# A change to a kernel

A Trainium2 kernel in raw Bass. Each change is traced through the code before it is run; then its result is given, and at the end why.

## The inputs

From the reference program:

~~~python
kernel_name = 'mk_flamingo_gated_d2_seqx_r4_f47b0b'
~~~

The reference program's inputs, by name, type and shape:

~~~text
x: float32 [8, 256, 256]
ctx_1024: float32 [8, 77, 256]
g_xattn: float32 [2]
g_ffn: float32 [2]
L0_xattn_Wq: float32 [256, 256]
L0_xattn_Wk: float32 [256, 256]
L0_xattn_Wv: float32 [256, 256]
L0_xattn_Wo: float32 [256, 256]
L0_ffn_wg: float32 [256, 8]
L0_ffn_w1: float32 [8, 256, 1024]
L0_ffn_b1: float32 [8, 1024]
L0_ffn_w2: float32 [8, 1024, 256]
L0_ffn_b2: float32 [8, 256]
L1_xattn_Wq: float32 [256, 256]
L1_xattn_bq: float32 [256]
L1_xattn_Wk: float32 [256, 256]
L1_xattn_bk: float32 [256]
L1_xattn_Wv: float32 [256, 256]
L1_xattn_bv: float32 [256]
L1_xattn_Wo: float32 [256, 256]
L1_xattn_bo: float32 [256]
L1_ffn_clip_x: float32 [1]
L1_ffn_clip_down: float32 [1]
L1_ffn_w_gate: float32 [704, 256]
L1_ffn_w_up: float32 [704, 256]
L1_ffn_w_down: float32 [256, 704]
~~~

## The kernel

This version passes the check below. Parts that the changes do not touch are left out, as marked.

~~~python
from contextlib import ExitStack
import numpy as np
import concourse.bass as bass
from concourse import mybir
F32 = mybir.dt.float32
BF16 = mybir.dt.bfloat16
U32 = mybir.dt.uint32
ALU = mybir.AluOpType
ACT = mybir.ActivationFunctionType
AX_X = mybir.AxisListType.X
ABSMAX = bass.bass_isa.ReduceOp.absmax
P = 128
B, TQ, D = 8, 256, 256
TC = 77
H, DH = 16, 16
DK = D // P
NT = B * TQ // P
E, F = 8, 1024
FK = F // P
CAP = B * TQ // E
SLOTS = E * CAP
I = 704
IK = (I + P - 1) // P
TAIL = I - (IK - 1) * P
NB = 512
TOPK = 5
EPS = 1e-5
QMAX = 127.0
# ... lines 29 to 35 stand in the diff
KC = TCP // KB
NC = (H // HB) * KC
GROUPS = ((0, 4), (4, 8), (8, NC))
NG = len(GROUPS)
class Round:
    def __init__(self, i, off, count):
        self.i, self.off, self.count = i, off, count
        self.parity = off % 2
        self.static = isinstance(i, int)
        self.n = 2 * i + off if self.static else i * 2 + off
    def shift(self, k):
        return Round(self.i, self.off + k, self.count)
    @property
    def valid(self):
        return not self.static or 0 <= self.n < self.count
    @property
    def half(self):
        return self.i + self.off // 2
class Stage:
    def __init__(self, sem, per):
        self.sem, self.per = sem, per
    def at(self, r, step=None):
        return r.n * self.per + (self.per if step is None else step)
def rounds(eng, body, count, first, last, lo, hi):
    for n in range(first, 2 * lo):
        body(Round(0, n, count))
    with eng.Fori(lo, hi) as i:
        body(Round(i, 0, count))
        body(Round(i, 1, count))
    for n in range(2 * hi, last + 1):
        body(Round(0, n, count))
def build(nc, a, out):
    with ExitStack() as ctx:
        def sb(name, shape, dt=F32):
            return ctx.enter_context(nc.sbuf_tensor(name, shape, dt))
        def sem(name):
            return ctx.enter_context(nc.semaphore(name))
        def stage(name, per):
            return Stage(sem(name), per)
        def carve(base, shapes):
            at, out = 0, []
            for shape in shapes:
                size = int(np.prod(shape))
                axes = "abcde"[:len(shape)]
                v = base[:, at:at + size]
                if len(shape) > 1:
                    v = v.rearrange(f"p ({' '.join(axes)}) -> p {' '.join(axes)}", **dict(zip(axes, shape)))
                out.append(v)
                at += size
            assert at <= base.shape[1], (at, base.shape)
            return out
        pool = sb("pool", [P, 9 * 2048])
        (kbd, prob, probT, k0T, xnT, qT, ao, aoT, x2T, zeros, vblk, vpk) = carve(pool, [
            (2, DK, P // DH, TC),
            (2, H, TCP), (2, NC, P), (DK, B * TC), (DK, TQ), (2, DK, TQ), (2, D), (2, DK, P), (2, DK, P), (1024,),
            (2, NC, HB, DH + 1),
            (KC, B, 2, DH)])
        v0s, = carve(vblk[0:TC].rearrange("p u c h d -> p (u c h d)"), [(HB, B, 2, DH)])
        (hid, yex, kvf, yg, wdTw) = carve(pool, [
            (2, FK, CAP), (2, CAP // P, D),
            (2, B // 2, 2, 2, D),
            (NT, D),
            (IK * D // 2,)])
        wdT = wdTw.bitcast(BF16).rearrange("p (m d) -> p m d", m=IK)
        hT = pool[:, 0:IK * B * TQ].rearrange("p (m s) -> p m s", m=IK)
        wbuf = sb("wbuf", [P, 4 * DK * F])
        w1, w2 = carve(wbuf, [(2, DK, F), (2, FK, D)])
        (_, wtT, wf, of, oT) = carve(wbuf, [(4096,), (DK, P), (4, P), (2, DK, D), (2, DK, TQ)])
# ... lines 104 to 110 stand in the diff
        wgT = w0b[:, 0:DK * I].bitcast(BF16).rearrange("p (g k i) -> p g k i", g=2, k=DK)
        w1b = sb("w1b", [P, 4 * DK * D])
        w1a, = carve(w1b, [(4, DK, D)])
        xqT = w1b[:].bitcast(BF16).rearrange("p (k s) -> p k s", k=DK)
        x = sb("x", [P, NT, D])
        ctxT = sb("ctxT", [P, DK, B * TC])
        wg = sb("wg", [P, DK, E])
        ident = sb("ident", [P, P])
        identb = sb("identb", [P, P], BF16)
        onesf = sb("onesf", [P, P])
        onesb = sb("onesb", [P, P], BF16)
        trib = sb("trib", [P, P], BF16)
        headmask = sb("headmask", [P, P // DH])
        iota8 = sb("iota8", [P, E])
        iotaT = sb("iotaT", [P, TQ])
# ... lines 126 to 128 left out
        magicc = sb("magicc", [P, 1])
        nmagic = sb("nmagic", [P, 1])
# ... lines 131 to 137 left out
        dft = sb("dft", [P, DK, TQ])
        idft = sb("idft", [P, DK, TQ])
        corrm = sb("corrm", [P, 4, TQ])
# ... lines 141 to 163 left out
        seen = sb("seen", [P, 2, E], BF16)
# ... lines 165 to 184 left out
        nc0 = sb("nc0", [P, 1])
        cw = sb("cw", [P, TOPK])
        cs = sb("cs", [P, 1])
        cr = sb("cr", [P, 1])
        amax = sb("amax", [P, NT])
        am1 = sb("am1", [P, 1])
        am2 = sb("am2", [P, 1])
        sx = sb("sx", [P, 2])
        wnat = sb("wnat", [P, IK, D])
        wab = sb("wab", [P, IK])
        wrec = sb("wrec", [P, IK])
        wsc = sb("wsc", [P, 3, IK])
        wq0 = sb("wq0", [P, IK, D], BF16)
        hmaxs = sb("hmaxs", [P, IK * B * TQ // NB])
# ... lines 199 to 206 stand in the diff
        wqs = (wq0[:], as_wq(xn[:].rearrange("p u t d -> p (u t d)")), as_wq(xn2[:].rearrange("p u t d -> p (u t d)")))
        wqd = wqs[2].rearrange("p m d -> p (m d)")[:, 0:2 * I].rearrange("p (h i) -> p h i", h=2)
        wnd = wnat[:].rearrange("p m d -> p (m d)")[:, 0:2 * I].rearrange("p (h i) -> p h i", h=2)
        ps = ctx.enter_context(nc.psum_tensor("ps", [P, 8, 512], F32))
        vdram = nc.dram_tensor("values_by_head", [HB, TCP, B * 2 * DH], F32, kind="Internal").ap()
        disp = nc.dram_tensor("dispatched", [SLOTS, D], F32, kind="Internal").ap()
        yexp = nc.dram_tensor("expert_rows", [SLOTS, D], F32, kind="Internal").ap()
        ld = {n: sem("loaded_" + n) for n in (
            "x0", "x1", "w0k", "w0v", "w0qo", "w1a", "ctxT", "small", "b1", "bias", "dft", "idft", "corrm", "wdft", "wnat0", "wnat1", "wnat2")}
        ldw1 = [sem(f"loaded_w1_{u}") for u in range(2)]
        ldw2 = [sem(f"loaded_w2_{u}") for u in range(2)]
        ldb2 = [sem(f"loaded_b2_{u}") for u in range(2)]
        lddsp = [sem(f"loaded_dispatched_{u}") for u in range(2)]
        zeroed = sem("dispatched_zeroed")
# ... lines 221 to 226 left out
        consts = stage("consts_ready", 1)
        tan = stage("gates_tanh", 1)
        ln1, rs1, ap1 = stage("ln1_statistics", 4), stage("ln1_rstd", 4), stage("ln1", 2)
        kb, vb = stage("keys_block_diagonal", 1), stage("values_block_diagonal", 1)
        pV, eV = sem("values_product"), sem("values_copied")
        vpad, vst, vld, vones = sem("values_padded"), sem("values_stored"), sem("values_loaded"), sem("value_ones")
        pk0, ek0 = stage("k0T_product", 1), stage("k0T_copied", 1)
        pA, eA = stage("xT_q_product", 2), stage("xT_q_copied", 2)
        pS, ms, ex = stage("scores", 2), stage("scores_less_max", 4), stage("probabilities", 2)
        pPT, ePT, pAV = stage("prob_transposed", 2 * NG), stage("probT_copied", 2 * NG), stage("attended", 2)
        nv = stage("attended_normalised", 4)
        pOT, eOT, pWO, x1s = stage("ao_transposed", 2), stage("aoT_copied", 2), stage("ao_projected", 2), stage("x1", 2)
        ln2, rs2, ap2 = stage("ln2_statistics", 4), stage("ln2_rstd", 4), stage("ln2", 2)
        pX2, eX2, pLG = stage("x2_transposed", 1), stage("x2T_copied", 1), stage("router_logits", 1)
        ga, gx, pLOC, sl = stage("chosen", 9), stage("gate_exp", 2), stage("positions", 1), stage("slots_known", 6)
        bulk = sem("gates_and_slots")
        pD, eD = stage("dsp_transposed", 1), stage("dspT_copied", 1)
        pG1, gl, pG2, ye = stage("hidden_product", 4), stage("hidden_gelu", 8), stage("expert_product", 1), stage("expert_rows", 1)
        pKV, eKV = sem("kv_product"), [sem("keys_biased"), sem("values_biased")]
        pKF, eKF = sem("kv_spectrum"), sem("kv_spectrum_copied")
        x2s, ln3, rs3, ap3, x2b = stage("x2", 2), stage("ln3_statistics", 4), stage("ln3_rstd", 4), stage("ln3", 2), stage("x2_bias", 1)
        pXH, eXH, pQF, pr = stage("xn_spectrum", 1), stage("xn_spectrum_copied", 1), stage("q_spectrum", 1), stage("spectra_products", 1)
        eQF, pr2, sp = stage("q_spectrum_copied", 1), stage("crossed_products", 1), stage("products_summed", 1)
        pCO, tk, tx, pWT, eWT, pWF, eWF = (stage("correlation", 1), stage("delays", 16), stage("delays_exp", 1), stage("delays_transposed", 1),
                                          stage("delaysT_copied", 1), stage("delay_spectra", 1), stage("delay_spectra_copied", 1))
        uv = stage("rolled_parts_crossed", 1)
        uu, uf, pOI, eOI, pY, x3s = stage("rolled_parts", 1), stage("rolled_spectrum", 1), stage("rolled_time", 1), stage("rolled_copied", 1), stage("rolled_projected", 1), stage("x3", 1)
# ... lines 254 to 265 stand in the diff
        UNITS = [(j, u) for j in range(2) for u in range(B // 2)]
        def kv_unit(n):
            j, u = UNITS[n]
            freq = ((2, 3), (4, 5)) if j == 0 else ((4, 5), (2, 6))
            return j, u, n % 2, freq[n % 2]
        def bias_kv(eng, n):
            j, u, bank, _ = kv_unit(n)
            eng.wait_ge(pKV, n + 1)
            if n >= 2:
                eng.wait_ge(pKF, n - 1)
            eng.tensor_tensor(kv[:, n % 2].rearrange("p (b d) -> p b d", b=2), ps[0:TC, bank, :].rearrange("p (b d) -> p b d", b=2),
                              bkv[:, None, j * D:(j + 1) * D].broadcast_to([TC, 2, D]), ALU.add).then_inc(eKV[j], 1)
        def spectrum(r, j, m=slice(0, 2)):
            return kvf[:, j, r.half, m, r.parity, :]
        NQ = B * TQ // NB
        def batch_of(n, t):
            return Round(0, 2 * n + t, B)
# ... lines 283 to 286 left out
        def load_gu(eng, m):
            eng.dma_start(wnat[:, 0:IK - 1, :], a["wgu"][m, 0:P * (IK - 1), :].rearrange("(m p) d -> p m d", p=P)).then_inc(ld[f"wnat{m}"], 16)
            eng.dma_start(wnat[0:TAIL, IK - 1, :], a["wgu"][m, P * (IK - 1):I, :]).then_inc(ld[f"wnat{m}"], 16)
        @block.sync
        def _(sp):
# ... lines 292 to 322 left out
            for dst, src in ((bkv[:], a["bkv"].partition_broadcast(TC)), (bq[:], a["bq"]), (bo[:], a["bo"].partition_broadcast(P)), (dcrow[:], a["dcrow"])):
                sp.dma_start(dst, src).then_inc(ld["bias"], 16)
# ... lines 325 to 342 left out
            load_dsp(Round(0, 0, E))
            load_dsp(Round(0, 1, E))
            rounds(sp, body, E, 0, E - 2, 1, (E - 2) // 2)
            ov = out.rearrange("(b t p) d -> b p t d", t=2, p=P)
            def store(r):
                sp.wait_ge(fin.sem, fin.at(r))
                sp.dma_start(ov[r.n], x[:, bass.ds(r.n * 2, 2), :]).then_inc(outs, 16)
            rounds(sp, store, B, 0, B - 1, 0, B // 2)
            sp.wait_ge(outs, 16 * B)
        @block.gpsimd
        def _(gp):
# ... lines 354 to 363 left out
            const(gp.memset(magicc[:], MAGIC))
            const(gp.memset(nmagic[:], -MAGIC))
# ... lines 366 to 370 left out
            const(gp.iota(iotaT[:], [[1, TQ]], base=0, channel_multiplier=0, allow_small_or_imprecise_dtypes=True))
# ... lines 372 to 382 left out
            def scales_of(r, ln, rs, ap, m, v, o, nm, nr):
                gp.wait_ge(ln.sem, ln.at(r, 4))
                gp.tensor_tensor(nm[:], zeroc[:], m[:, :, 0], ALU.subtract).then_inc(rs.sem, 1)
                gp.tensor_tensor(v[:], m[:, :, 1], epsc[:], ALU.add).then_inc(rs.sem, 1)
# ... lines 387 to 391 left out
                gp.tensor_tensor(nr[:], nm[:], o[:], ALU.mult).then_inc(rs.sem, 1)
            def keys(r):
                if r.shift(-2).valid:
                    gp.wait_ge(pS.sem, pS.at(r.shift(-2)))
                for k in range(DK):
                    ins = gp.tensor_tensor(kbd[:, r.parity, k], k0T[:, k, None, bass.ds(r.n * TC, TC)].broadcast_to([P, P // DH, TC]),
                                           headmask[:, :, None].broadcast_to([P, P // DH, TC]), ALU.mult)
                ins.then_inc(kb.sem, 1)
            def values(r):
                if r.shift(-2).valid:
                    gp.wait_ge(pAV.sem, pAV.at(r.shift(-2)))
                for g in range(2):
                    ins = gp.tensor_tensor(vblk[:, r.parity, g * KC:(g + 1) * KC, :, 0:DH],
                                           vpk[:, :, r.n, g, None, :].broadcast_to([P, KC, HB, DH]),
                                           headmask[:, None, :, None].broadcast_to([P, KC, HB, DH]), ALU.mult)
                ins.then_inc(vb.sem, 1)
            def scatter(r):
                gp.wait_ge(sl.sem, sl.at(r))
                alone(gp)
                for t in range(2):
                    gp.indirect_dma_start(out=disp, out_offset=bass.IndirectOffsetOnAxis(ap=slots[:, r.parity, t:t + 1], axis=0),
                                          in_=xn2[:, r.parity, t, :], in_offset=None, bounds_check=SLOTS - 1,
                                          oob_is_err=False).then_inc(scat[r.parity][t], 16)
            scales_of(Round(0, 0, B), ln1, rs1, ap1, mv, vare, rstd, nmean, nmr)
            gp.wait_ge(ek0.sem, 4)
            keys(Round(0, 0, B))
            scales_of(Round(0, 1, B), ln1, rs1, ap1, mv, vare, rstd, nmean, nmr)
# ... lines 419 to 423 left out
            values(Round(0, 0, B))
# ... lines 425 to 437 left out
            rounds(gp, body, B, 0, B, 1, 3)
            gp.wait_ge(tan.sem, 2)
            gp.wait_ge(ld["bias"], 64)
            gp.tensor_scalar(bo[:], bo[:], gates4[:, 1:2], None, ALU.mult).then_inc(bosc, 1)
# ... lines 442 to 448 left out
            def gather(lo, hi):
                for t in range(lo, hi):
                    gp.indirect_dma_start(out=yg[:, t, :], out_offset=None, in_=yexp,
                                          in_offset=bass.IndirectOffsetOnAxis(ap=slotg[:, t:t + 1], axis=0)).then_inc(gath[t // 2], 16)
            def body3(r, tiles=None):
# ... lines 454 to 456 left out
                if c.valid:
# ... lines 458 to 462 left out
                    for m in range(2):
                        ins = gp.tensor_tensor(prod[:, c.parity, 2 + m], qs[:, c.parity, 1 - m], spectrum(c, 0, m), ALU.mult)
# ... lines 465 to 470 left out
            for n in range(len(gathers) - 1):
                body3(Round(0, n, B), gathers[n:n + 2])
            for n in range(len(gathers) - 1, B + 3):
                body3(Round(0, n, B))
            def add_bias(r):
                gp.wait_ge(ap3.sem, ap3.at(r))
                gp.tensor_tensor(x[:, bass.ds(r.n * 2, 2), :], x[:, bass.ds(r.n * 2, 2), :],
                                 bo[:, None, :].broadcast_to([P, 2, D]), ALU.add).then_inc(x2b.sem, 1)
            rounds(gp, add_bias, B, 0, B - 1, 0, B // 2)
            def crossed(r):
                if r.shift(-2).valid:
                    gp.wait_ge(uf.sem, uf.at(r.shift(-2)))
                for m in range(2):
                    ins = gp.tensor_tensor(u2[:, r.parity, m].rearrange("p (h d) -> p h d", h=H),
                                           spectrum(r, 1, 1 - m).rearrange("p (h d) -> p h d", h=H),
                                           wf[:, 2 + m, bass.ds(r.n * H, H)][:, :, None].broadcast_to([P, H, DH]), ALU.mult)
                ins.then_inc(uv.sem, 1)
            def body4(r):
                if r.static and r.n == 0:
                    gp.wait_ge(eKF, 2 * B)
                if r.shift(1).valid:
                    crossed(r.shift(1))
                if r.shift(-2).valid:
                    scales_of(r.shift(-2), ln4, rs4, ap4, mv2, vare2, rstd2, nmean2, nmr2)
            gp.wait_ge(eWF.sem, 1)
            rounds(gp, body4, B, -1, B + 1, 2, 3)
            gp.wait_ge(sc, 1)
            gp.partition_all_reduce(am2[:], am1[:], P, ABSMAX).then_inc(arx, 1)
            gp.wait_ge(sc, 4)
# ... lines 500 to 517 stand in the diff
            ring = (ps[:, 4], ps[:, 5])
            def mm(o, l, r, k, n):
                return pe.matmul(o, l, r, start=(k == 0), stop=(k == n - 1))
            def k0():
                pe.wait_ge(ld["ctxT"], 16)
                pe.wait_ge(ld["w0k"], 16)
                for c in range(DK):
                    for n in range(2):
                        cols = slice(n * B * TC // 2, (n + 1) * B * TC // 2)
                        for k in range(DK):
                            ins = mm(ps[:, 2 * c + n, 0:B * TC // 2], w0[:, 1, k, c * P:(c + 1) * P], ctxT[:, k, cols], k, DK)
                        ins.then_inc(pk0.sem, 1)
            def v0():
                pe.wait_ge(ld["w0v"], 16)
                for b in range(B):
                    for k in range(DK):
# ... lines 534 to 555 left out
            def turn_in(r):
# ... lines 557 to 560 left out
                for t in range(2):
                    for k in range(DK):
                        ins = pe.transpose(ring[1][:, k * TQ + t * P:k * TQ + (t + 1) * P], xn[:, r.parity, t, k * P:(k + 1) * P], ident[:])
                ins.then_inc(pA.sem, 1)
            def proj(r):
# ... lines 566 to 569 left out
                for c in range(DK):
                    for k in range(DK):
                        ins = mm(ring[0][:, c * TQ:(c + 1) * TQ], w0[:, 0, k, c * P:(c + 1) * P], xnT[:, k], k, DK)
# ... lines 573 to 712 left out
            rounds(pe, body, B, -1, B, 1, 3)
            pe.wait_ge(sl.sem, sl.at(Round(0, B - 1, B)))
# ... lines 715 to 755 left out
            rounds(pe, expert, E, -1, E, 1, 3)
            kv_time(2)
            kv_time(3)
            def turn_gu(m, first):
                pe.wait_ge(wp, 5 * (m + 1))
                for k in range(DK):
                    dst = ps[:, 4 + k, 0:IK * P // 2].bitcast(BF16)
                    if m == 1:
                        pe.wait_ge(ewp, k + 1)
                    else:
                        pe.wait_ge(gl.sem, gl.at(Round(0, E - 1, E)))
                    for i in range(IK):
                        n = P if i < IK - 1 else TAIL
# ... lines 769 to 773 left out
            for g in range(2):
                pe.wait_ge(ewp, 3 + g)
                dst = ps[:, 4 + g, 0:3 * D // 2].bitcast(BF16).rearrange("p (m d) -> p m d", m=3)
                for i in range(3):
                    m = 3 * g + i
                    n = P if m < IK - 1 else TAIL
# ... lines 780 to 783 left out
            pe.wait_ge(ye.sem, ye.at(Round(0, E - 1, E)))
# ... lines 785 to 790 left out
            def xspec(r):
# ... lines 792 to 796 left out
                for m in range(DK):
                    for k in range(DK):
                        ins = mm(ps[:, r.parity, m * TQ:(m + 1) * TQ], xn[:, r.parity, k, m * P:(m + 1) * P], dft[:, k], k, DK)
# ... lines 800 to 818 left out
            pe.wait_ge(ld["bias"], 64)
            rounds(pe, spectra, B, 0, B, 2, B // 2)
            pe.wait_ge(eXH.sem, eXH.at(Round(0, B - 1, B)))
            kv_time(4)
            kv_time(5)
            pe.wait_ge(sp.sem, sp.at(Round(0, B - 1, B)))
            pe.wait_ge(ld["corrm"], 16)
            for j in range(4):
                ins = mm(ps[:, 3, 0:TQ], pc[:, j].rearrange("p b h -> p (b h)"), corrm[:, j], j, 4)
# ... lines 828 to 833 left out
            for k in range(DK):
                ins = pe.transpose(ps[:, 3, TQ + k * P:TQ + (k + 1) * P], wts[:, 0, k * P:(k + 1) * P], ident[:])
# ... lines 836 to 844 left out
            def back(r):
# ... lines 846 to 848 left out
                for m in range(DK):
                    for k in range(DK):
                        ins = mm(ps[:, r.parity, m * TQ:(m + 1) * TQ], of[:, r.parity, k, m * P:(m + 1) * P], idft[:, k], k, DK)
# ... lines 852 to 868 left out
            rounds(pe, backs, B, 0, B, 2, B // 2)
            def turn_x(r):
# ... lines 871 to 873 left out
                for t in range(2):
                    for k in range(DK):
                        o = k * TQ + t * P
                        ins = pe.transpose(ps[:, r.parity, o:o + P], yg[:, r.n * 2 + t, k * P:(k + 1) * P], ident[:])
                ins.then_inc(pXQ.sem, 1)
            def gate_up(r):
                pe.wait_ge(eXQ.sem, (r.n + 1) * 2)
                for m in range(IK):
                    n = P if m < IK - 1 else TAIL
                    q = (r, m - 3) if m >= 3 else (r.shift(-1), m + 3)
                    if q[0].valid:
                        if q[1] in GC:
                            pe.wait_ge(ue.sem, ue.at(q[0], GC.index(q[1]) + 1))
                        else:
                            pe.wait_ge(hh.sem, hh.at(q[0], VC.index(q[1]) + 1))
                    for g in range(2):
                        for k in range(DK):
                            ins = mm(ps[0:n, 2 + 2 * (m % 3) + g, :], wgT[:, g, k, m * P:m * P + n], xqT[:, k, bass.ds(r.n * NB, NB)], k, DK)
                    ins.then_inc(pGU.sem, 1)
                    if m == 2 and r.n < NQ - 1:
# ... lines 894 to 897 left out
            for n in range(NQ):
                gate_up(Round(0, n, NQ))
            def down_last(r):
                pe.wait_ge(hqa.sem, hqa.at(r))
                pe.wait_ge(hqv.sem, hqv.at(r))
                if r.shift(-2).valid:
                    pe.wait_ge(dns.sem, dns.at(r.shift(-2)))
                for t in range(2):
                    for m in range(IK):
                        n = P if m < IK - 1 else TAIL
                        ins = mm(ps[:, r.parity, t * D:(t + 1) * D], hq[0:n, r.parity, m, t * P:(t + 1) * P], wdT[0:n, m], m, IK)
                ins.then_inc(pDN.sem, 1)
            rounds(pe, down_last, B, 0, B - 1, 1, B // 2)
        @block.scalar
        def _(act):
            act.wait_ge(ld["small"], 48)
            act.activation(gates4[:], gates4[:], ACT.Tanh).then_inc(tan.sem, 1)
            act.activation(clips[:], clips[:], ACT.Exp, scale=-1.0).then_inc(tan.sem, 1)
# ... lines 916 to 943 left out
            def normalise_with(r, rs, ap, rr, nr, dst):
                act.wait_ge(rs.sem, rs.at(r))
                for t in range(2):
                    act.activation(dst(t), x[:, r.n * 2 + t, :], ACT.Identity, bias=nr[:, t:t + 1], scale=rr[:, t:t + 1]).then_inc(ap.sem, 1)
# ... lines 948 to 962 left out
            def gate(r):
                act.wait_ge(ga.sem, ga.at(r, 5))
                for t in range(2):
                    act.activation(gexp[:, t], ps[:, 3, t * E:(t + 1) * E], ACT.Exp, bias=ntop[:, t:t + 1],
                                   accum_out=gsum[:, bass.ds(r.n * 2 + t, 1)]).then_inc(gx.sem, 1)
# ... lines 968 to 993 left out
            norm1(Round(0, 0, B))
            rounds(act, body, B, -1, B, 1, 3)
# ... lines 996 to 1002 left out
            def gelu(r):
                if r.shift(-2).valid:
                    act.wait_ge(pG2.sem, pG2.at(r.shift(-2)))
                for f in range(FK):
                    act.wait_ge(pG1.sem, pG1.at(r, f // 2 + 1))
                    act.activation(hid[:, r.parity, f], ps[:, 2 + f // 2, (f % 2) * CAP:(f % 2 + 1) * CAP], ACT.Gelu_apprx_tanh,
                                   bias=b1[:, bass.ds(r.n * FK + f, 1)]).then_inc(gl.sem, 1)
# ... lines 1010 to 1018 left out
            rounds(act, gelu_store, E, 0, E, 1, E // 2)
# ... lines 1020 to 1023 left out
            for g in range(2):
# ... lines 1025 to 1028 left out
                else:
                    act.copy(wdT[:, 3:5].rearrange("p m d -> p (m d)"), src[:, 0:2 * D]).then_inc(ewp, 1)
                    act.copy(wdT[0:TAIL, 5], src[0:TAIL, 2 * D:3 * D]).then_inc(ewp, 1)
# ... lines 1032 to 1054 left out
            rounds(act, spectra, B, 0, B + 1, 2, B // 2)
            act.wait_ge(tk.sem, 4)
            act.activation(cw[:], c8[:, 0:TOPK], ACT.Exp, bias=nc0[:], accum_out=cs[:]).then_inc(tx.sem, 1)
# ... lines 1058 to 1060 left out
            act.copy(wtT[:].rearrange("p k s -> p (k s)"), ps[:, 3, TQ:2 * TQ]).then_inc(eWT.sem, 1)
# ... lines 1062 to 1073 left out
                q = r.shift(-2)
                if q.valid:
                    normalise_with(q, rs4, ap4, rstd2, nmr2, lambda t: yg[:, q.n * 2 + t, :])
            rounds(act, back, B, 0, B + 1, 1, B // 2)
            def round_x(r):
                f = yg[:, bass.ds(r.n * 2, 2), :]
                act.activation(f, f, ACT.Identity, bias=magicc[:], scale=sx[:, 1:2]).then_inc(xq1.sem, 1)
            def copy_xq(r):
                act.wait_ge(pXQ.sem, pXQ.at(r))
                act.activation(xqT[:, :, r.n * TQ:(r.n + 1) * TQ], ps[:, r.parity, :].rearrange("p (k s) -> p k s", k=DK),
                               ACT.Identity, bias=nmagic[:]).then_inc(eXQ.sem, 1)
            def silu(r):
                for m in range(IK):
                    n = P if m < IK - 1 else TAIL
# ... lines 1088 to 1104 stand in the diff
            act.wait_ge(sc, 4)
            for n in range(2):
                round_x(Round(0, n, B))
            for t in range(2):
                copy_xq(batch_of(0, t))
            for n in range(NQ):
                silu(Round(0, n, NQ))
# ... lines 1112 to 1128 stand in the diff
                if r.shift(-1).valid:
                    dv.wait_ge(rs.sem, rs.at(r.shift(-1)))
                alone(dv)
                for t in range(2):
                    dv.bn_stats(s[:, t], tile_of(r, t)).then_inc(ln.sem, 1)
                dv.wait_ge(ln.sem, ln.at(r, 2))
                alone(dv)
                for t in range(2):
                    dv.bn_aggr(m[:, t], s[:, t]).then_inc(ln.sem, 1)
            def tile_of(r, t):
                return x[:, r.n * 2 + t, :]
            def norm1(r):
                statistics(r, ln1, rs1, st, mv)
            def less_max(r, t):
# ... lines 1143 to 1151 left out
                dv.tensor_tensor(prob[:, t, 0:whole * SH, 0:TC].rearrange("p (n h) k -> p n h k", h=SH), s,
                                 mx[:, t, 0:whole * SH].rearrange("p (n h) -> p n h", h=SH)[:, :, :, None].broadcast_to([P, whole, SH, TC]),
                                 ALU.subtract)
                dv.tensor_tensor(prob[:, t, whole * SH:H, 0:TC], s4, mx[:, t, whole * SH:H][:, :, None].broadcast_to([P, n, TC]),
                                 ALU.subtract).then_inc(ms.sem, 1)
            def normalise(r, t):
# ... lines 1158 to 1163 left out
                dv.tensor_tensor(ao[:, t].rearrange("p (h d) -> p h d", h=H), v[:, :, 0:DH],
                                 rden[:, t][:, :, None].broadcast_to([P, H, DH]), ALU.mult).then_inc(nv.sem, 1)
            def residual1(r, t):
                dv.wait_ge(pWO.sem, pWO.at(r, t + 1))
                dv.scalar_tensor_tensor(tile_of(r, t), ps[:, 3, 0:D], gates4[:, 0:1], tile_of(r, t), ALU.mult, ALU.add).then_inc(x1s.sem, 1)
# ... lines 1169 to 1171 left out
            def choose(r):
# ... lines 1173 to 1180 left out
                dv.tensor_scalar(ntop[:], top[:, :, 0], -1.0, None, ALU.mult).then_inc(ga.sem, 1)
# ... lines 1182 to 1191 left out
                dv.tensor_tensor(seen1[:], mask[:, r.parity, 0], mask[:, r.parity, 1], ALU.add).then_inc(ga.sem, 1)
# ... lines 1193 to 1195 left out
                dv.tensor_tensor(seen[:, 1 - r.parity], seen[:, r.parity], seen1[:], ALU.add).then_inc(ga.sem, 1)
            def place(r, first):
# ... lines 1198 to 1203 left out
                if first:
                    dv.wait_ge(pLOC.sem, pLOC.at(r))
                    lo = ps[:, 3, 0:2 * E].rearrange("p (t e) -> p t e", t=2)
                    step(dv.tensor_tensor(lm[:], lo, mask[:, r.parity], ALU.mult))
                    step(dv.tensor_reduce(pos[:], lm[:], AX_X, ALU.add))
                    return
                at = bass.ds(r.n * 2, 2)
                step(dv.scalar_tensor_tensor(slot[:, at], eidx[:, r.parity], float(CAP), pos[:], ALU.mult, ALU.add))
                step(dv.tensor_scalar(keep[:, at], pos[:], float(CAP), None, ALU.is_le))
                step(dv.tensor_scalar(skip[:], keep[:, at], -2.0 * SLOTS, 2.0 * SLOTS - 1, ALU.mult, ALU.add))
# ... lines 1214 to 1216 left out
                step(dv.tensor_tensor(slots[:, r.parity], slot[:, at], skip[:], ALU.add))
# ... lines 1218 to 1244 left out
            dv.memset(wnat[TAIL:P, IK - 1, :], 1.0).then_inc(wtail, 1)
            dv.wait_ge(ld["x0"], 16)
            norm1(Round(0, 0, B))
            norm1(Round(0, 1, B))
# ... lines 1249 to 1254 left out
            less_max(Round(0, 0, B), 0)
            rounds(dv, body, B, 0, B, 1, 3)
            dv.tensor_scalar(slot[:], slot[:], -1.0, float(SLOTS - 1), ALU.add, ALU.min).then_inc(bulk, 1)
# ... lines 1258 to 1260 left out
            dv.tensor_scalar(grec[:], grec[:], gates4[:, 2:3], None, ALU.mult).then_inc(bulk, 1)
            dv.wait_ge(bulk, 4)
            dv.tensor_tensor(gk[:], grec[:], keep[:], ALU.mult).then_inc(bulk, 1)
            dv.tensor_scalar(clips[:], clips[:], QMAX, QMAX, ALU.mult, ALU.add).then_inc(sch, 1)
            dv.wait_ge(sch, 1)
            dv.reciprocal(clipr[:], clips[:]).then_inc(sch, 1)
            dv.wait_ge(ld["bias"], 64)
            for n in range(2):
                bias_kv(dv, n)
            def quantise(m, v, o):
# ... lines 1271 to 1274 left out
                dv.tensor_scalar(wsc[:, m, 0:nr], wab[:, 0:nr], 1.0 / QMAX, None, ALU.mult).then_inc(wp, 1)
# ... lines 1276 to 1278 left out
                dv.tensor_tensor(v, v, wrec[:, 0:nr][:, :, None].broadcast_to([P, nr, v.shape[2]]), ALU.mult).then_inc(wp, 1)
                dv.wait_ge(wp, 5 * m + 4)
                dv.tensor_scalar(o, v, MAGIC, MAGIC, ALU.add, ALU.subtract).then_inc(wp, 1)
            def quantise_one(m):
                if m < 2:
                    quantise(m, wnat[:], wqs[m])
                else:
                    quantise(m, wnd, wqd)
                    for h in range(2):
                        dv.tensor_scalar(diag[:, h], ident[:], wsc[:, 2, h:h + 1], None, ALU.mult).then_inc(wp, 1)
            def expert(r):
# ... lines 1290 to 1297 left out
                if q.valid:
# ... lines 1299 to 1302 left out
                    dv.tensor_tensor(yex[:, q.parity], ps[:, 6 + q.parity, :].rearrange("p (t d) -> p t d", t=2),
                                     b2[:, q.parity][:, None, :].broadcast_to([P, 2, D]), ALU.add).then_inc(ye.sem, 1)
            rounds(dv, expert, E, 0, E + 1, 2, 4)
            bias_kv(dv, 2)
            bias_kv(dv, 3)
            def residual2(r):
                for t in range(2):
                    dv.scalar_tensor_tensor(tile_of(r, t), yg[:, r.n * 2 + t, :], gk[:, bass.ds(r.n * 2 + t, 1)], tile_of(r, t),
                                            ALU.mult, ALU.add).then_inc(x2s.sem, 1)
                dv.wait_ge(x2s.sem, x2s.at(r))
                statistics(r, ln3, rs3, st, mv)
            def products(r):
                dv.wait_ge(eQF.sem, eQF.at(r))
                dv.tensor_tensor(prod[:, r.parity, 0:2], qs[:, r.parity], spectrum(r, 0), ALU.mult).then_inc(pr.sem, 1)
            def summed(r):
                dv.wait_ge(pr.sem, pr.at(r))
                dv.wait_ge(pr2.sem, pr2.at(r))
                dv.tensor_reduce(pc[:, :, r.n, :], prod[:, r.parity].rearrange("p j (h d) -> p j h d", h=H), AX_X, ALU.add).then_inc(sp.sem, 1)
# ... lines 1321 to 1330 left out
            for n in range(B + 4):
                layer1(Round(0, n, B))
# ... lines 1333 to 1341 left out
            step(dv.tensor_copy(corr[:], ps[:, 3, 0:TQ]))
            step(dv.max(c8[:], corr[:]))
            step(dv.max_index(ci[:], c8[:], corr[:]))
            step(dv.tensor_scalar(nc0[:], c8[:, 0:1], -1.0, None, ALU.mult))
# ... lines 1346 to 1348 left out
            step(dv.tensor_scalar(cw[:], cw[:], cr[:], None, ALU.mult))
            for k in range(TOPK):
                ins = dv.tensor_scalar(wts[:, k], iotaT[:], cif[:, k:k + 1], cw[:, k:k + 1], ALU.is_equal, ALU.mult)
# ... lines 1352 to 1354 left out
            for k in range(1, TOPK):
                step(dv.tensor_tensor(wts[:, 0], wts[:, 0], wts[:, k], ALU.add))
# ... lines 1357 to 1360 left out
            def parts(r):
                if r.shift(-2).valid:
                    dv.wait_ge(uf.sem, uf.at(r.shift(-2)))
                dv.tensor_tensor(u1[:, r.parity].rearrange("p m (h d) -> p m h d", h=H),
                                 spectrum(r, 1).rearrange("p m (h d) -> p m h d", h=H),
                                 wf[:, 0:2, bass.ds(r.n * H, H)][:, :, :, None].broadcast_to([P, 2, H, DH]), ALU.mult).then_inc(uu.sem, 1)
            def rolled(r):
# ... lines 1368 to 1371 left out
                dv.tensor_tensor(of[:, r.parity], u1[:, r.parity], u2[:, r.parity], ALU.add).then_inc(uf.sem, 1)
            def residual3(r):
                dv.wait_ge(pY.sem, pY.at(r))
                dv.wait_ge(x2b.sem, x2b.at(r))
                xv = x[:, bass.ds(r.n * 2, 2), :]
                dv.scalar_tensor_tensor(xv, ps[:, 4 + r.parity, :].rearrange("p (t d) -> p t d", t=2), gates4[:, 1:2], xv,
                                        ALU.mult, ALU.add).then_inc(x3s.sem, 1)
                dv.wait_ge(x3s.sem, x3s.at(r))
                statistics(r, ln4, rs4, st2, mv2)
            def largest(r):
                dv.wait_ge(ap4.sem, ap4.at(r))
                dv.tensor_reduce(amax[:, bass.ds(r.n * 2, 2)], yg[:, bass.ds(r.n * 2, 2), :], AX_X, ALU.max,
# ... lines 1384 to 1395 left out
            rounds(dv, layer1b, B, -1, B + 2, 2, 3)
            dv.wait_ge(mx4.sem, mx4.at(Round(0, B - 1, B)))
            dv.tensor_reduce(am1[:], amax[:], AX_X, ALU.max).then_inc(sc, 1)
            dv.wait_ge(arx, 1)
            dv.tensor_scalar(sx[:, 0:1], am2[:], clipr[:, 0:1], None, ALU.mult).then_inc(sc, 1)
            dv.wait_ge(sc, 2)
            dv.reciprocal(sx[:, 1:2], sx[:, 0:1]).then_inc(sc, 1)
            dv.tensor_scalar(sgu[:], wsc[:, 0:2], sx[:, 0:1], None, ALU.mult).then_inc(sc, 1)
            dv.wait_ge(sc, 4)
            def clip_x(r):
                f = yg[:, bass.ds(r.n * 2, 2), :]
                if r.n < 2:
                    dv.wait_ge(xq1.sem, xq1.at(r))
                else:
                    dv.wait_ge(xg1, r.n - 1)
                dv.tensor_scalar(f, f, MAGIC + QMAX, MAGIC - QMAX - 1.0, ALU.min, ALU.max).then_inc(xqs.sem, 1)
# ... lines 1412 to 1429 stand in the diff
                    dv.wait_ge(hp.sem, hp.at(r, GC.index(m) + 1))
                else:
                    dv.wait_ge(hh.sem, hh.at(r, VC.index(m) + 1))
                at = r.n * IK + m
                dv.tensor_reduce(hmaxs[0:n, at:at + 1], hT[0:n, m, r.n * NB:(r.n + 1) * NB], AX_X, ALU.max,
# ... lines 1435 to 1469 stand in the diff
    n = np.arange(TQ)
    cos = lambda f: np.cos(2 * np.pi * ((np.outer(n, f)) % TQ) / TQ)
    sin = lambda f: np.sin(2 * np.pi * ((np.outer(n, f)) % TQ) / TQ)
    f = np.arange(P)
    c, s, nyq = cos(f), sin(f), cos([P])
    s0 = s.copy()
    s0[:, 0:1] = nyq
    dft = np.concatenate([c, s0], 1)
    weight = np.where(f == 0, 1.0, 2.0) / TQ
    ic, is_ = (c * weight).T, (s * weight).T
    isn = is_.copy()
    isn[0] = nyq[:, 0] / TQ
    idft = np.concatenate([ic, isn], 0)
    m1 = ic.copy()
    m2 = ic.copy()
    m2[0] = nyq[:, 0] / TQ
# ... lines 1486 to 1491 left out
    dc[0, 0] = TQ
    return {
        "dft": g(dft.reshape(DK, P, TQ).transpose(1, 0, 2)),
        "idft": g(idft.reshape(DK, P, TQ).transpose(1, 0, 2)),
# ... lines 1496 to 1499 left out
def kernel(**inputs):
# ... lines 1501 to 1505 left out
    arrays = {
        "x": v["x"].reshape(B * TQ, D),
# ... lines 1508 to 1527 left out
    out = nc.dram_tensor("out", [B * TQ, D], F32, kind="ExternalOutput").ap()
    build(nc, args, out)
    r = run_bass_kernel_spmd(nc, [arrays], core_ids=[0])
    return r.results[0]["out"].reshape(B, TQ, D)
~~~

## The check

Each version is built for the chip and then run in the instruction-level simulator with its race detector on. The run must end, and the outputs must be finite and agree with the reference within bounds. A version can fail by a data race, a semaphore race, a deadlock, NaN or inf, wrong values, a read of memory that it has not written, or a refusal by the build. The simulator fills memory that was never written with NaN and refuses most reads of bytes that still belong to an earlier tile.

## Change 1, to the kernel above

~~~diff
--- before.py
+++ after.py
@@ -29,7 +29,8 @@
 MAGIC = 1.5 * 2.0 ** 23
 GC = (1, 4)
 VC = tuple(m for m in range(IK) if m not in GC)
-HA = 2
+HR = 3
+HA = 4
 SH = 6
 TCP = 80
 HB, KB = 8, 16
@@ -104,7 +105,7 @@
         (xh, prod, qs) = carve(wbuf, [(2, DK, TQ), (2, 4, D), (2, 2, D)])
         (corr, wts) = carve(wbuf, [(TQ,), (TOPK, TQ)])
         (u1, u2) = carve(wbuf, [(2, 2, D), (2, 2, D)])
-        hr, hqw = carve(wbuf, [(2, IK, TQ), (2 * IK * TQ // 2,)])
+        hqw, silp, upp = carve(wbuf, [(2 * IK * TQ // 2,), (2, NB), (2, NB)])
         hq = hqw.bitcast(BF16).rearrange("p (u m s) -> p u m s", u=2, m=IK)
         w0b = sb("w0b", [P, 4 * DK * D])
         w0, = carve(w0b, [(4, DK, D)])
@@ -199,8 +200,6 @@
         sgu = sb("sgu", [P, 2, IK])
         diag = sb("diag", [P, DK, P])
         dscale = sb("dscale", [P, D])
-        silp = sb("silp", [P, NB])
-        upp = sb("upp", [P, NB])
         warm = sb("warm", [P, 1])
         def as_wq(m):
             return m[:, 0:IK * D // 2].bitcast(BF16).rearrange("p (m d) -> p m d", m=IK)
@@ -254,12 +253,12 @@
         ln4, rs4, ap4, mx4 = stage("ln4_statistics", 4), stage("ln4_rstd", 4), stage("ln4", 2), stage("ln4_max", 1)
         bosc = sem("bias_scaled")
         wp, pwp, ewp = sem("weights_quantised"), sem("weights_transposed"), sem("weightsT_copied")
-        sc, arx = sem("activation_scale"), sem("activation_max_all")
+        sc, arx = sem("activation_scale"), sem("max_of_all_partitions")
         xq1, xg1 = stage("x_rounded", 1), sem("x_rounded_gpsimd")
         xqs, pXQ, eXQ = stage("x_clipped", 1), stage("xq_transposed", 1), stage("xqT_copied", 1)
         pGU, si, hh = stage("gate_up_product", IK), stage("gate_silu", IK), stage("hidden_gated", len(VC))
         ue, hp = stage("up_scaled", len(GC)), stage("hidden_gated_gpsimd", len(GC))
-        hmx, arh = sem("hidden_max"), sem("hidden_max_all")
+        hmx, hqg = sem("hidden_max"), stage("hidden_rounded_gpsimd", 1)
         hq1, hqc, hqa, hqv = stage("hidden_rounded", 1), stage("hidden_clipped", 1), stage("hidden_quantised_act", 1), stage("hidden_quantised_vector", 1)
         sch = sem("hidden_scale")
         pDN, dns, fin = stage("down_product", 1), stage("down_scaled", 1), stage("final", 1)
@@ -500,18 +499,28 @@
             for n in range(2, B):
                 f = yg[:, 2 * n:2 * n + 2, :]
                 gp.tensor_scalar(f, f, sx[:, 1:2], MAGIC, ALU.mult, ALU.add).then_inc(xg1, 1)
+            gp.wait_ge(xg1, B - 2)
+            gp.memset(hT[TAIL:P, IK - 1, :], 0.0).then_inc(xg1, 1)
+            gp.wait_ge(xg1, B - 1)
             for b in range(NQ):
                 r = Round(0, b, NQ)
                 for j, m in enumerate(GC):
                     gp.wait_ge(ue.sem, ue.at(r, j + 1))
                     gp.wait_ge(si.sem, si.at(r, m + 1))
                     n = P if m < IK - 1 else TAIL
-                    gp.tensor_tensor(hT[0:n, m, b * NB:(b + 1) * NB], silp[0:n], upp[0:n], ALU.mult).then_inc(hp.sem, 1)
-            gp.wait_ge(hmx, IK * NQ + 3)
-            gp.partition_all_reduce(am2[:], am1[:], P, ABSMAX).then_inc(arh, 1)
+                    u = (b * len(GC) + j) % 2
+                    gp.tensor_tensor(hT[0:n, m, b * NB:(b + 1) * NB], silp[0:n, u], upp[0:n, u], ALU.mult).then_inc(hp.sem, 1)
+            gp.wait_ge(hmx, IK * NQ + 2)
+            gp.partition_all_reduce(am2[:], am1[:], P, ABSMAX).then_inc(arx, 1)
+            def round_h(r):
+                f = hT[:, HR:, bass.ds(r.n * TQ, TQ)]
+                gp.tensor_scalar(f, f, sx[:, 1:2], MAGIC, ALU.mult, ALU.add).then_inc(hqg.sem, 1)
             def last(r):
                 gp.wait_ge(dns.sem, dns.at(r))
                 gp.tensor_tensor(x[:, bass.ds(r.n * 2, 2), :], x[:, bass.ds(r.n * 2, 2), :], xn[:, r.parity], ALU.add).then_inc(fin.sem, 1)
+            gp.wait_ge(sch, 5)
+            for n in range(B):
+                round_h(Round(0, n, B))
             rounds(gp, last, B, 0, B - 1, 0, B // 2)
         @block.tensor
         def _(pe):
@@ -1088,17 +1097,17 @@
                     act.wait_ge(pGU.sem, pGU.at(r, m + 1))
                     j = (GC if m in GC else VC).index(m)
                     if m in GC:
-                        q = (r, j - 1) if j else (r.shift(-1), len(GC) - 1)
-                        if q[0].valid:
-                            act.wait_ge(hp.sem, hp.at(q[0], q[1] + 1))
-                        act.activation(silp[0:n], ps[0:n, 2 + 2 * (m % 3), :], ACT.Silu, scale=sgu[0:n, 0, m:m + 1]).then_inc(si.sem, 1)
-                        act.activation(upp[0:n], ps[0:n, 3 + 2 * (m % 3), :], ACT.Identity, scale=sgu[0:n, 1, m:m + 1]).then_inc(ue.sem, 1)
+                        g = r.n * len(GC) + j
+                        if g >= 2:
+                            act.wait_ge(hp.sem, g - 1)
+                        act.activation(silp[0:n, g % 2], ps[0:n, 2 + 2 * (m % 3), :], ACT.Silu, scale=sgu[0:n, 0, m:m + 1]).then_inc(si.sem, 1)
+                        act.activation(upp[0:n, g % 2], ps[0:n, 3 + 2 * (m % 3), :], ACT.Identity, scale=sgu[0:n, 1, m:m + 1]).then_inc(ue.sem, 1)
                     else:
                         g = r.n * len(VC) + j
                         if g >= 2:
                             act.wait_ge(hh.sem, g - 1)
                         act.activation(sil[0:n, g % 2], ps[0:n, 2 + 2 * (m % 3), :], ACT.Silu, scale=sgu[0:n, 0, m:m + 1]).then_inc(si.sem, 1)
-                    if m == 3 and r.n < NQ - 1:
+                    if m == 2 and r.n < NQ - 1:
                         for t in range(2):
                             copy_xq(batch_of(r.n + 1, t))
             act.activation(warm[:], epsc[:, 0:1], ACT.Silu)
@@ -1112,17 +1121,16 @@
             act.wait_ge(sch, 5)
             def quant_h(r):
                 if r.valid:
-                    if r.shift(-2).valid:
-                        act.wait_ge(hqv.sem, hqv.at(r.shift(-2)))
-                        act.wait_ge(hqa.sem, hqa.at(r.shift(-2)))
-                    act.activation(hr[:, r.parity], hT[:, :, bass.ds(r.n * TQ, TQ)], ACT.Identity, bias=magicc[:], scale=sx[:, 1:2]).then_inc(hq1.sem, 1)
+                    f = hT[:, 0:HR, bass.ds(r.n * TQ, TQ)]
+                    act.activation(f, f, ACT.Identity, bias=magicc[:], scale=sx[:, 1:2]).then_inc(hq1.sem, 1)
                 q = r.shift(-1)
                 if q.valid:
                     act.wait_ge(hqc.sem, hqc.at(q))
                     if q.shift(-2).valid:
                         act.wait_ge(pDN.sem, pDN.at(q.shift(-2)))
-                    act.activation(hq[:, q.parity, 0:HA], hr[:, q.parity, 0:HA], ACT.Identity, bias=nmagic[:]).then_inc(hqa.sem, 1)
-            rounds(act, quant_h, B, 0, B, 2, B // 2)
+                    act.activation(hq[:, q.parity, 0:HA], hT[:, 0:HA, bass.ds(q.n * TQ, TQ)], ACT.Identity, bias=nmagic[:]).then_inc(hqa.sem, 1)
+            for n in range(B + 1):
+                quant_h(Round(0, n, B))
         @block.vector
         def _(dv):
             def statistics(r, ln, rs, s, m):
@@ -1412,18 +1420,18 @@
             dv.memset(hmaxs[:], 0.0).then_inc(hmx, 1)
             for n in range(B):
                 clip_x(Round(0, n, B))
-            dv.memset(hT[TAIL:P, IK - 1, :], 0.0).then_inc(hmx, 1)
-            dv.wait_ge(hmx, 2)
+            dv.wait_ge(hmx, 1)
             def gated(r):
                 for j, m in enumerate(VC):
                     n = P if m < IK - 1 else TAIL
                     dv.wait_ge(si.sem, si.at(r, m + 1))
                     h = hT[0:n, m, r.n * NB:(r.n + 1) * NB]
                     dv.scalar_tensor_tensor(h, ps[0:n, 3 + 2 * (m % 3), :], sgu[0:n, 1, m:m + 1], sil[0:n, (r.n * len(VC) + j) % 2], ALU.mult, ALU.mult).then_inc(hh.sem, 1)
+                    if j == 0 and r.shift(-1).valid:
+                        hidden_max(r.shift(-1), VC[-1])
+                        hidden_max(r.shift(-1), GC[-1])
                     for done in ((), (0,), (2, 1), (3,))[j]:
                         hidden_max(r, done)
-                hidden_max(r, VC[-1])
-                hidden_max(r, GC[-1])
             def hidden_max(r, m):
                 n = P if m < IK - 1 else TAIL
                 if m in GC:
@@ -1435,35 +1443,45 @@
                                  apply_absolute_value=True).then_inc(hmx, 1)
             for n in range(NQ):
                 gated(Round(0, n, NQ))
-            dv.wait_ge(hmx, 2 + IK * NQ)
+            hidden_max(Round(0, NQ - 1, NQ), VC[-1])
+            hidden_max(Round(0, NQ - 1, NQ), GC[-1])
+            dv.wait_ge(hmx, 1 + IK * NQ)
+            dv.wait_ge(xg1, B - 1)
             dv.tensor_reduce(am1[:], hmaxs[:], AX_X, ALU.max).then_inc(hmx, 1)
-            dv.wait_ge(arh, 1)
+            dv.wait_ge(arx, 2)
             dv.tensor_scalar(sx[:, 0:1], am2[:], clipr[:, 1:2], None, ALU.mult).then_inc(sch, 1)
             dv.wait_ge(sch, 3)
             dv.wait_ge(ewp, 8)
             dv.reciprocal(sx[:, 1:2], sx[:, 0:1]).then_inc(sch, 1)
             dv.tensor_scalar(dscale[:], dscale[:], sx[:, 0:1], gates4[:, 3:4], ALU.mult, ALU.mult).then_inc(sch, 1)
             dv.wait_ge(sch, 5)
+            def clip_h(r):
+                f = hT[:, :, bass.ds(r.n * TQ, TQ)]
+                dv.wait_ge(hq1.sem, hq1.at(r))
+                dv.wait_ge(hqg.sem, hqg.at(r))
+                dv.tensor_scalar(f, f, MAGIC - QMAX - 1.0, MAGIC + QMAX, ALU.max, ALU.min).then_inc(hqc.sem, 1)
             def quant_h(r):
-                f = hr[:, r.parity]
-                dv.wait_ge(hq1.sem, hq1.at(r))
-                dv.tensor_scalar(f, f, MAGIC - QMAX - 1.0, MAGIC + QMAX, ALU.max, ALU.min).then_inc(hqc.sem, 1)
                 dv.wait_ge(hqc.sem, hqc.at(r))
                 if r.shift(-2).valid:
                     dv.wait_ge(pDN.sem, pDN.at(r.shift(-2)))
-                dv.tensor_scalar(hq[:, r.parity, HA:], f[:, HA:], MAGIC, None, ALU.subtract).then_inc(hqv.sem, 1)
+                dv.tensor_scalar(hq[:, r.parity, HA:], hT[:, HA:, bass.ds(r.n * TQ, TQ)], MAGIC, None, ALU.subtract).then_inc(hqv.sem, 1)
             def scale_down(r):
                 dv.wait_ge(pDN.sem, pDN.at(r))
                 if r.shift(-2).valid:
                     dv.wait_ge(fin.sem, fin.at(r.shift(-2)))
                 dv.tensor_tensor(xn[:, r.parity], ps[:, r.parity, :].rearrange("p (t d) -> p t d", t=2),
                                  dscale[:, None, :].broadcast_to([P, 2, D]), ALU.mult).then_inc(dns.sem, 1)
-            def last(r):
+            clip_h(Round(0, 0, B))
+            for n in range(B + 1):
+                r = Round(0, n, B)
+                if n and r.shift(1).valid:
+                    clip_h(r.shift(1))
                 if r.valid:
                     quant_h(r)
+                if n == 0:
+                    clip_h(r.shift(1))
                 if r.shift(-1).valid:
                     scale_down(r.shift(-1))
-            rounds(dv, last, B, 0, B, 2, B // 2)
 CONSTS = 19
 ZEROS = 14
 def constants():
~~~

### Trace

1. Hunks in order.
   - Constants: HR = 3 is new and HA goes from 2 to 4.
   - `wbuf` carve: `hr` goes; `hqw`, `silp` (2, NB) and `upp` (2, NB) are carved, and the two standalone SBUF tensors are removed.
   - Semaphores: `arh` goes and `arx` serves twice; stage `hqg` is added.
   - GpSimd: memset of the `hT` tail on `xg1`, two-slot products, wait `hmx` IK*NQ+2, new `round_h`.
   - ScalarE: two-slot `silp`/`upp`, `copy_xq` at m == 2, in-place rounding of `hT[:, 0:HR]`, static loop.
   - VectorE: tail memset removed, `hidden_max` of m = 5 and 4 deferred one round, new counts, `clip_h` split out, static loop.

2. Carve sizes. `wbuf` has 4*2*1024 = 8192 words. `hqw` takes 2*6*256/2 = 1536 words (0..1536), `silp` 1024 (1536..2560) and `upp` 1024 (2560..3584), so the assert holds. The bf16 view of `hqw` has 3072 elements = 2*6*256. Standalone SBUF use falls by 4 KiB per partition.

3. Do `silp`/`upp` now overwrite live data? Words 1536..3584 alias `w1` (0..4096), `prod` (1024..3072), `qs` (3072..4096) and `u2` (1024..2048). The first writer is `silu(Round(0, 0, NQ))` on ScalarE, after `act.wait_ge(sc, 4)`. VectorE brings `sc` to 4 only after `mx4` for the last batch, which follows `residual3`, the projection, and `rolled`, the last reader of `u2`. `w1`, `prod` and `qs` are consumed earlier still. `wtT`, `wf`, `of` and `oT` begin at word 4096 and are not touched. Closed by `sc`.

4. Two-slot handshake. ScalarE uses g = r.n*2 + j and waits `hp >= g - 1` from g = 2. `hp` gains one per product, so g - 1 means products 0..g-2 are complete, and slot g%2 was last read by product g-2. First trip g = 2 waits 1; middle g = 5 waits 4; last g = 7 waits 6. GpSimd reads u = (b*2 + j) % 2, the same slot, after `ue.at(r, j+1)` = 2b+j+1 and `si.at(r, m+1)`. Neither GC index is 5, so n is 128 each time. Both operands start at partition 0.

5. Can `copy_xq` at m == 2 deadlock or race? The PE branch is also at m == 2, after the `pGU` increment for m = 2; its lines 894 to 897 are left out. ScalarE has already met that `pGU` count and done its m = 2 silu. The printed part of `turn_x` reads `yg`, which VectorE clips for all eight batches before `gated`. `gate_up(r+1)` needs `eXQ` = (r+2)*2, which arrives earlier now. Columns of `xqT` for r+1 differ from those PE reads for r. PSUM banks 0 and 1 are apart from the gate/up banks 2..7. No printed line makes a cycle.

6. Tail memset moved. GpSimd increments `xg1` six times for n = 2..7, waits B-2 = 6, clears `hT[64:128, 5, :]`, and waits B-1 = 7. VectorE's `clip_x` waits at most 6 for n = 7, which increment seven cannot fill early, since it is issued after six is reached. `hT` covers pool words 0..12288; m = 5 is 10240..12288, inside `kvf` (5120..13312). The last readers of `kvf`, `parts` and `crossed`, finish before `sc` reaches 4, which GpSimd has waited for. `yg` starts at 13312, outside. In `gated` VectorE writes m = 5 only on partitions 0..63, so those bytes are disjoint from the memset.

7. `hmx` counts. The memset of `hmaxs` gives 1 and `dv.wait_ge(hmx, 1)` covers it. `gated(0)` takes maxima for m = 0, 2, 1, 3. `gated(1)` adds round 0's m = 5 and 4 after its j = 0, and so on to round 3, then the final two after the loop: 4 + 6 + 6 + 6 + 2 = 24. The wait is 1+24 = 25, the `am1` reduce makes 26, and GpSimd waits 26. `arx` becomes 2 and VectorE waits 2. The first reduction was waited at `arx >= 1` before `am1` was rewritten, and both increments come from one queue.

8. Does deferring the maxima block anything? `hidden_max(r-1, 4)` waits `hp.at(r-1, 2)`, whose product needs ScalarE's `ue` and `si` of round r-1. ScalarE there waits for `hp` of an older product and for earlier `hh` counts, all issued before the deferred max. The PE bank waits, such as `hh.at(r-1, 3)` for m = 0, are met inside `gated(r-1)`. No loop.

9. Second quantisation. `sch`: 1, 2 early, then 3, 4, 5; ScalarE and GpSimd both wait 5 before touching `hT`. By then VectorE has waited on every `hidden_max`, hence on every `hh` and `hp` write, and on the tail memset by `xg1 >= 7`. ScalarE rounds m = 0..2 and GpSimd rounds m = 3..5, tail included, so every byte clipped is initialised and no block is rounded twice.

10. Is m = 3 read safely by ScalarE when GpSimd rounded it? `clip_h` waits both `hq1.at(r)` and `hqg.at(r)`, clips all six blocks in place, then increments `hqc`. ScalarE waits `hqc.at(q)` before reading 0..3; VectorE waits `hqc.at(r)` before reading 4..5. The `hq` slices split as 0:4 and 4:6, complete and disjoint. Windows of different batches do not meet, so rounding r+1 beside clipping r is free of conflict.

11. Loop by hand. VectorE: clip 0, quant 0, clip 1; n = 1: clip 2, quant 1, scale 0; n = 4: clip 5, quant 4, scale 3; n = 6: clip 7; n = 7: quant 7, scale 6; n = 8: scale 7. Eight clips, eight quants, eight scales. Clip n+1 needs ScalarE's round n+1, which sits behind its q = n-1 step, needing `hqc` = n and `pDN.at(n-3)`. At n = 4 that is `pDN` of batch 1, which needs `hqa`/`hqv` of batch 1 (given) and, for batch 1, no `dns`. At n = 6, `pDN` of batch 3 needs `dns` of batch 1, given at n = 2. The chain always points backward.

12. GpSimd performs all eight `round_h` before `last`; these wait on nothing past `sch`. `scale_down(2)` waits `fin.at(0)`, which GpSimd reaches afterwards from `dns` of batch 0. `hq` slot reuse still waits `pDN` of r-2 on both writers.

13. Values. GpSimd multiplies then adds MAGIC, while ScalarE's affine is one fused operation by the Trainium skill's ScalarE page. Only near-ties could differ, by one quantum, and the x path already mixes both forms. The max/min order with bounds MAGIC-128 and MAGIC+127 is unchanged. `partition_all_reduce` with ABSMAX sees nonnegative maxima.

14. No fault is found. The riskiest new access is `clip_h` over `hT` rounded in place by two engines, closed by the waits on `hq1` and `hqg` together with `xg1 >= 7` for the tail. The forecast is a pass, with residual doubt in the omitted PE and scalar lines.

Verdict before the run: it passes the check (chance of passing: 88 in 100).

### Result

The version passed the check.

## Why change 1 passed

A near version failed with a data race:

~~~text
RaceCondition: Serialization hazard (Pool instruction with Q7 core 4 writing SBUF partitions 64-79 then Pool instruction with Q7 core 0 writing SBUF partitions 64-79): the earlier instruction is Pool instruction #271 and engine Pool is only synchronized with Pool instructions through #264 when the current instruction issues; two Q7 cores both reading, or both writing, the same 16 SBUF partitions at the same time can corrupt data and hang the Pool engine (seen on trn2 hardware). Make the Pool engine wait for the earlier instruction's completion before it issues the current one.
Earlier instruction:
[cut]
~~~

From that version to this one (the hunks that bear on the fault; 11 others are left out):

~~~diff
--- before.py
+++ after.py
@@ -502,5 +500,7 @@
                 f = yg[:, 2 * n:2 * n + 2, :]
                 gp.tensor_scalar(f, f, sx[:, 1:2], MAGIC, ALU.mult, ALU.add).then_inc(xg1, 1)
+            gp.wait_ge(xg1, B - 2)
             gp.memset(hT[TAIL:P, IK - 1, :], 0.0).then_inc(xg1, 1)
+            gp.wait_ge(xg1, B - 1)
             for b in range(NQ):
                 r = Round(0, b, NQ)
~~~

The easiest place to break is the tail memset on the Pool queue. `gp.memset(hT[TAIL:P, IK - 1, :], 0.0)` has `TAIL` = 64, so its Q7 core 0 writes SBUF partitions 64-79. The `yg` `tensor_scalar` instructions before it start at partition 0, so there core 4 writes those partitions. That is the message's pair: core 4 earlier, core 0 later. The near version put nothing between them; the message does not name the source lines, so instruction #271 is likely the last `yg` rounding.

Here `gp.wait_ge(xg1, B - 2)` waits for all six roundings before the memset issues. `gp.wait_ge(xg1, B - 1)` waits for the memset before the first product into `hT[0:n, m, ...]`, which starts at 0 and would form the reverse pair (not run). The `ue` and `si` waits before that first product do not cover the memset. Separate destination bytes do not help, because the hazard is two cores on the same 16 partitions.

The deciding rule is the message's: the Pool engine must wait for the earlier instruction's completion. The Trainium skill's GPSIMD page agrees that consecutive Pool instructions are no barrier between cores. The other risks close by counts: 24 maxima plus one memset meet `1 + IK * NQ`, and `hp.sem, g - 1` protects each `silp`/`upp` slot.

On a chip. No chip run of this version is shown, and a pass in the simulator leaves that open.

The trace in hindsight. Step 6 came nearest: it lists six increments, the wait for `B - 2`, the memset of `hT[64:128, 5, :]` and the wait for 7. It uses them only for the count VectorE sees, the `kvf` alias and disjoint bytes. It never asks which Q7 core serves partitions 64-79 before and after the memset, so the purpose of both waits is missed. Step 14 then names `clip_h` as the riskiest access, which steps 9 to 11 do close. Steps 7, 8 and 11 carry the semaphore counts and the absence of a cycle. Step 5 rests partly on left-out PE lines; the pass settles that in the simulator, along with the doubt about omitted lines in step 14 and the rounding difference in step 13.

To carry over. When a GpSimd instruction starting at a nonzero partition is placed among instructions starting at 0, map each one's Q7 cores to SBUF partitions. Check for a completion wait both before and after it, even where the bytes are disjoint.
